# A change to a kernel

A Trainium2 kernel in raw Bass. Each change is traced through the code before it is run; then its result is given, and at the end why.

## The inputs

From the reference program:

~~~python
kernel_name = 'mk_xattn_ffn_d2_seqx_r4_b40b0f'
~~~

The reference program's inputs, by name, type and shape:

~~~text
x: float32 [2, 1024, 256]
ctx_1024: float32 [2, 77, 256]
mask_BxS2_bf1: bool [2, 77]
L0_xattn_Wq: float32 [256, 256]
L0_xattn_bq: float32 [256]
L0_xattn_Wk: float32 [256, 256]
L0_xattn_bk: float32 [256]
L0_xattn_Wv: float32 [256, 256]
L0_xattn_bv: float32 [256]
L0_xattn_Wo: float32 [256, 256]
L0_xattn_bo: float32 [256]
L0_xattn_rk_table: float32 [257, 16]
L0_xattn_rv_table: float32 [257, 16]
L0_ffn_router_weight: float32 [8, 256]
L0_ffn_router_bias: float32 [8]
L0_ffn_gate_up_proj: float32 [8, 256, 1024]
L0_ffn_gate_up_bias: float32 [8, 1024]
L0_ffn_down_proj: float32 [8, 512, 256]
L0_ffn_down_bias: float32 [8, 256]
L1_xattn_ln_x_g: float32 [256]
L1_xattn_ln_x_b: float32 [256]
L1_xattn_ln_l_g: float32 [256]
L1_xattn_ln_l_b: float32 [256]
L1_xattn_qn_g: float32 [64]
L1_xattn_kn_g: float32 [64]
L1_xattn_Wq: float32 [256, 1024]
L1_xattn_Wkv: float32 [256, 2048]
L1_xattn_Wout: float32 [1024, 256]
L1_xattn_bout: float32 [256]
L1_ffn_Wg: float32 [256, 8]
L1_ffn_W1: float32 [8, 256, 1024]
L1_ffn_b1: float32 [8, 1024]
L1_ffn_W2: float32 [8, 1024, 256]
L1_ffn_b2: float32 [8, 256]
~~~

## The kernel

This version passes the check below. Parts that the changes do not touch are left out, as marked.

~~~python
from contextlib import ExitStack, contextmanager
import concourse.bass as bass
from concourse import mybir
import numpy as np
F32 = mybir.dt.float32
F32R = mybir.dt.float32r
BF16 = mybir.dt.bfloat16
I32 = mybir.dt.int32
U32 = mybir.dt.uint32
U8 = mybir.dt.uint8
ALU = mybir.AluOpType
ACT = mybir.ActivationFunctionType
# ... lines 13 to 36 left out
SLOT_COLS = TOPK * TILES
# ... lines 38 to 147 left out
        self.nc, self.I, self.C, self.ident = nc, I, C, ident
# ... lines 149 to 161 left out
        C, I = self.C, self.I
# ... lines 163 to 204 left out
def layer0_attention(nc, I, xres, ident, C):
    with phase(nc) as ctx:
# ... lines 207 to 368 left out
        py = ctx.enter_context(nc.psum_tensor("a0_py", [P, BANK], F32))
# ... lines 370 to 431 left out
        def _(pe):
# ... lines 433 to 473 left out
            def weigh(n):
                i, r, blocks = ROUNDS[n]
                t = value_order[i]
                b = t // (SEQ // P)
                pe.wait_ge(t_out, n + 1)
                if r == 0 and i:
                    pe.wait_ge(o_out, i)
                for j, block_ in enumerate(blocks):
                    if t not in near_tiles:
                        h, heads = first_head[block_], heads_in[block_]
                        ins = nc.tensor.matmul(po[:, h:h + heads, :], probT[:, n % 2, j, :], vpacked[:, block_, b, 0:heads, :],
                                               start=r == 0 and j == 0, stop=True, skip_group_check=True)
                        continue
                    h, c = block_
                    if c is None:
                        rows, rhs, dst = CTX, vones[:, 0, b, h, :], po[:, h, :]
                    else:
                        g, m = divmod(h, GROUP)
                        rows, dst = BAND // 2, po[:, g * GROUP:(g + 1) * GROUP, :]
                        rhs = rv[:, near_tiles.index(t) % NEAR, c, GROUP - 1 - m:2 * GROUP - 1 - m, :]
                    ins = nc.tensor.matmul(dst, probT[0:rows, n % 2, j, :], rhs,
                                           start=r == 0 and j == 0, stop=True, skip_group_check=True)
                ins.then_inc(pt_used, 1)
# ... lines 497 to 514 left out
            for n, (i, r, blocks) in enumerate(ROUNDS):
                if n + 1 < len(ROUNDS):
                    turn(n + 1)
                weigh(n)
# ... lines 519 to 613 left out
def front(nc, name, layer, xres, xn, xnT, ident, lists, constants, constants_loaded, xn_rows, rows_stored, load_constants, load_weights):
    with phase(nc) as ctx:
        sb = lambda n, s, d=F32: ctx.enter_context(nc.sbuf_tensor(f"{name}_{n}", s, d))
        sem = lambda n: nc.alloc_semaphore(f"{name}_{n}")
        Wr, br, iota, lane, before = constants
# ... lines 619 to 647 left out
        part = sb("part", [P, 2, SLOT_COLS], I32)
# ... lines 649 to 723 left out
        def _(dve):
# ... lines 725 to 811 left out
            s.mark(v.tensor_scalar(part[:, 0, :], posi[:, :], P - 1, None, ALU.bitwise_and))
            s.after(v.tensor_scalar(part[:, 1, :], posi[:, :], 7, None, ALU.arith_shift_right))
            s.after(v.tensor_copy(partf[:, :, :], part[:, :, :]))
# ... lines 815 to 854 left out
        py = [ps(f"py{i}", [P, BANK]) for i in range(2)]
# ... lines 856 to 860 left out
        after = follow(ctx, h)
# ... lines 862 to 1029 left out
        self.W, self.w_loaded, self.I = W, w_loaded, I
# ... lines 1031 to 1111 left out
def mixture(nc, I, xres, ident, layer, gates, y_rows, follow, xnT=None):
# ... lines 1113 to 1183 left out
PARTS = [[8, 0, 1, 2], [3, 4, 5, 6, 7]]
PIECES = ["Ka", "Kb", "c", "Qa", "Qb", "Kta", "V0", "Ktb", "V1", "Ktc", "Qta", "Qtb", "V2", "V3"]
FRONT = {0: "Ka", 2: "c", 4: "Qb", 6: "Kta", 8: "Ktb", 10: "Ktc", 12: "Qtb", 14: "V3"}
# ... lines 1187 to 1208 left out
def layer1_attention(nc, I, xres, ident, C, latT, W, w_loaded, gates, y_rows):
    with phase(nc) as outer:
# ... lines 1211 to 1218 left out
        S = SEQ // P
# ... lines 1220 to 1245 left out
        sums, py = slot[0][:, SEQ + P:SEQ + 3 * P], slot[1][:, SEQ + P:SEQ + P + E]
# ... lines 1247 to 1261 left out
        def _(sp):
# ... lines 1263 to 1277 left out
            def spread_queries(pair, k):
                sp.wait_ge(qlow, pair.g * 2 + (k + 1))
                for h in range(2):
                    for part in range(2):
                        sp.dma_start(QHL[part * D1:(part + 1) * D1, pair.parity, h, k * BANK:(k + 1) * BANK].bitcast(F32),
                                     QT[h * D1:(h + 1) * D1, part, k * BANK:(k + 1) * BANK].bitcast(F32)).then_inc(q_spread[k], 16)
# ... lines 1284 to 1358 left out
        def _(pe):
# ... lines 1360 to 1364 left out
            def piece(pair, step):
                k = PIECES.index(step)
                if k or not (isinstance(pair.g, int) and pair.g == 0):
                    before = PIECES[k - 1]
                    owner = pair if k else Pair(pair.g - 1, 0, 0, 0)
                    if before in COPIED:
                        pe.wait_ge(act_freed, count(owner, before, COPIED))
                    else:
                        pe.wait_ge(dve_freed, count(owner, before, SPLIT))
                if k == 0:
                    pe.wait_ge(w_loaded[pair.parity], (pair.g - pair.parity) * 8 + 16)
                if step == "c" and isinstance(pair.g, int) and pair.hp == 0:
                    pe.wait_ge(bridge.stood_in, (pair.b + 1) * 3)
                b, par = pair.b, pair.parity
                ctx = ctxT[:, :, b * CTX:(b + 1) * CTX]
                lo = HALF if step.endswith("b") else 0
                if step == "c":
                    project(side[0:CTX, 0:P], ctx, 1, par)
                    ins = project(side[0:CTX, P:2 * P], ctx, 2, par)
                elif len(step) == 2:
                    first, tiles = (2 * int(step[1]), 2) if step[0] == "V" else (lo, HALF)
                    for j in range(tiles):
                        t = b * S + first + j
                        ins = project(side[:, j * P:(j + 1) * P], latT[:, :, t * P:(t + 1) * P], "QKV".index(step[0]), par)
                else:
                    pe.wait_ge(scaled, pair.g * 2 + (1 if step[0] == "K" else 2))
                    nat = knat if step[0] == "K" else qnat
                    if step == "Ktc":
                        ins = t_.transpose(side[:, 0:CTX], nat[0:CTX, S, :], ident[0:CTX, 0:CTX])
                    else:
                        for j in range(HALF):
                            ins = t_.transpose(side[:, j * P:(j + 1) * P], nat[:, lo + j, :], ident[:, :])
                ins.then_inc(filled, 1)
            def score(pair, u):
                out = slot[u % 2]
                t, h = tile_head(u)
                if u == 0:
                    pe.wait_ge(k_spread, (pair.g + 1) * 192)
                if u % (UNITS // 2) == 0:
                    pe.wait_ge(q_spread[u // (UNITS // 2)], (pair.g + 1) * 64)
                q = QHL[:, pair.parity, h, t * P:(t + 1) * P]
                for lo, hi in ((0, BANK), (BANK, SEQ), (SEQ, W2)):
                    for part in range(2):
                        ins = t_.matmul(out[:, lo:hi], q, KHL[:, pair.parity, h, part, lo:hi],
                                        start=part == 0, stop=part == 1)
                    ins.then_inc(bank_filled, 1)
            def turn(pair, u):
                out = slot[u % 2]
                t_.transpose(out[0:CTX, SEQ:SEQ + P], prob[:, u % 2, SEQ:KEYS], ident[:, :]).then_inc(turned, 1)
                for j in range(S):
                    ins = t_.transpose(out[:, j * P:(j + 1) * P], prob[:, u % 2, j * P:(j + 1) * P], ident[:, :])
                    if j % HALF == HALF - 1:
                        ins.then_inc(turned, 1)
            def weigh(pair, gi, part):
                if part == 0:
                    pe.wait_ge(probT_act, pair.g * UNITS + (gi + 1) * 4)
                    pe.wait_ge(probT_dve, pair.g * UNITS + (gi + 1) * 4)
                    if gi or not (isinstance(pair.g, int) and pair.g == 0):
                        pe.wait_ge(normalised, pair.g * GROUPS + gi)
                    if gi == 0:
                        pe.wait_ge(act_freed, count(pair, "V3", COPIED))
                for j in PARTS[part]:
                    rows = P if j < S else CTX
                    for h in range(2):
                        ins = t_.matmul(po_t[h * D1:(h + 1) * D1, :], V[0:rows, pair.parity, j, h, :], probT[0:rows, gi % 2, j, h, :],
                                        start=j == PARTS[0][0], stop=j == PARTS[-1][-1])
                if part == len(PARTS) - 1:
                    ins.then_inc(weighed, 1)
            def turn_sums(pair, gi):
                pe.wait_ge(widened, pair.g * GROUPS + (gi + 1))
                for t in range(2):
                    ins = t_.transpose(sums[:, t * P:(t + 1) * P],
                                       rwide[:, t, :, :].rearrange("p h d -> p (h d)"), ident[:, :])
                ins.then_inc(r_turned, 1)
            def project_outputs(pair, gi, t):
                if t == 0:
                    pe.wait_ge(normalised, pair.g * GROUPS + (gi + 1))
                t_.matmul(py, OT[:, t * P:(t + 1) * P], Wout[:, bass.ds(pair.hp, 1), :].rearrange("p a n -> p (a n)"),
                          start=True, stop=True).then_inc(y_done, 1)
            start = Pair(0, 0, 0, 0)
            for step in PIECES:
                if step in TILES_BEFORE:
                    bridge.turn(pe, TILES_BEFORE[step])
                    if step[0] == "K" and len(step) == 2:
                        pe.wait_ge(bridge.copied, TILES_BEFORE[step].stop)
                piece(start, step)
            bridge.turn(pe, LAST_TILES)
            pe.wait_ge(bridge.copied, TILES)
            pe.wait_ge(padded, 10)
            score(start, 0)
            score(start, 1)
            pe.wait_ge(w_out_loaded, 32)
            def body(pair):
                after = pair.next()
                for u in range(0, UNITS, 2):
                    one_before, two_before = group_before(pair, u, 1), group_before(pair, u, 2)
                    pe.wait_ge(exped, pair.g * UNITS + (u + 1))
                    if u % 4 == 2 and one_before[0]:
                        turn_sums(*one_before)
                    turn(pair, u)
                    pe.wait_ge(exped, pair.g * UNITS + (u + 2))
                    if two_before[0]:
                        project_outputs(*two_before, u // 2 % 2)
                    turn(pair, u + 1)
                    for k in range(2):
                        nxt = ahead(pair, u + k, 2)
                        if nxt[0]:
                            pe.wait_ge(probT_act, pair.g * UNITS + (u + k + 1))
                            pe.wait_ge(probT_dve, pair.g * UNITS + (u + k + 1))
# ... lines 1474 to 1481 stand in the diff
            last = Pair(BATCH * PAIRS - 1, BATCH - 1, PAIRS - 1, (PAIRS - 1) % 2)
            pe.wait_ge(probT_act, BATCH * PAIRS * UNITS)
            turn_sums(last, GROUPS - 1)
            project_outputs(last, GROUPS - 2, 0)
            for part in range(len(PARTS)):
                weigh(last, GROUPS - 1, part)
            for gi, t in ((GROUPS - 2, 1), (GROUPS - 1, 0), (GROUPS - 1, 1)):
                pe.wait_ge(added, BATCH * PAIRS * GROUPS * 2 - (GROUPS - gi) * 2 + t)
                project_outputs(last, gi, t)
        @block.scalar
        def _(act):
            a_ = nc.scalar
            def piece(pair, step):
                act.wait_ge(filled, count(pair, step, PIECES))
                first = isinstance(pair.g, int) and pair.g == 0
                lo = HALF if step.endswith("b") else 0
                half = side[:, :].rearrange("p (t h d) -> p t h d", h=2, d=D1)
                Vp = V[:, pair.parity]
                K = knat[:, :, :].rearrange("p t (h d) -> p t h d", h=2)
                Q = qnat[:, :, :].rearrange("p t (h d) -> p t h d", h=2)
                if step == "Ka" and first:
                    act.wait_ge(set_up, NSET)
                if step in QUERY_TURNS:
                    k = QUERY_TURNS.index(step)
                    if not first:
                        act.wait_ge(qlow, pair.g * 2 - (1 - k))
                    a_.activation(qgam[:, k, :], side[:, :], ACT.Copy, scale=gamma[:, 0:1]).then_inc(act_freed, 1)
                elif step in ("Ka", "Kb", "Qa", "Qb"):
                    a_.activation((K if step[0] == "K" else Q)[:, lo:lo + HALF], half, ACT.Copy).then_inc(act_freed, 1)
                elif step == "c":
                    a_.activation(K[0:CTX, S], half[0:CTX, 0], ACT.Copy)
                    a_.activation(Vp[0:CTX, S], half[0:CTX, 1], ACT.Identity,
                                  scale=valid[:, pair.b:pair.b + 1]).then_inc(act_freed, 1)
                elif step[0] == "V":
                    lo = 2 * int(step[1])
                    a_.activation(Vp[:, lo:lo + 2], half[:, 0:2], ACT.Copy).then_inc(act_freed, 1)
                else:
                    if step == "Kta" and not first:
                        act.wait_ge(k_spread, pair.g * 192)
                    lo = {"Kta": 0, "Ktb": BANK, "Ktc": SEQ}[step]
                    hi = min(lo + BANK, KEYS)
                    a_.activation(KT[:, 0, lo:hi], side[:, 0:hi - lo], ACT.Copy).then_inc(high, 1)
            def exponentials(pair, u):
                act.wait_ge(peaked, pair.g * UNITS + (u + 1))
                bias = npeak[:, u % 2:u % 2 + 1]
                a_.activation(prob[:, u % 2, 0:SEQ], slot[u % 2][:, 0:SEQ], ACT.Exp, bias=bias, accum_out=latent_sum[:, u % 2:u % 2 + 1])
                a_.activation(prob[:, u % 2, SEQ:KEYS], slot[u % 2][:, SEQ:KEYS], ACT.Exp, bias=bias).then_inc(exped, 1)
            def copy_rest(pair, u):
                one_before, two_before = group_before(pair, u, 1), group_before(pair, u, 2)
                if u % 2 == 1 and two_before[0]:
                    act.wait_ge(added, (two_before[0].g * GROUPS + two_before[1]) * 2 + (u // 2 % 2 + 1))
                if u % 4 == 2 and one_before[0]:
                    act.wait_ge(r_out, one_before[0].g * GROUPS + (one_before[1] + 1))
                act.wait_ge(turned, (pair.g * UNITS + u) * 3 + 3)
                t, h = tile_head(u)
                a_.activation(probT[:, u // 4 % 2, HALF:KT_TILES, h, u % 2 * P:(u % 2 + 1) * P],
                              slot[u % 2][:, HALF * P:KT_TILES * P].rearrange("p (t q) -> p t q", q=P), ACT.Copy).then_inc(probT_act, 1)
            start = Pair(0, 0, 0, 0)
            for step in PIECES:
                if step in TILES_BEFORE:
                    bridge.copy(act, TILES_BEFORE[step])
                piece(start, step)
            bridge.copy(act, LAST_TILES)
            exponentials(start, 0)
            exponentials(start, 1)
            def body(pair):
                after = pair.next()
                for u in range(0, UNITS, 2):
                    copy_rest(pair, u)
                    copy_rest(pair, u + 1)
                    first, second = ahead(pair, u, 2), ahead(pair, u, 3)
                    if first[0]:
                        exponentials(*first)
                    if after and u in FRONT:
                        piece(after, FRONT[u])
                    if second[0]:
                        exponentials(*second)
                    if after and u in BEHIND:
                        piece(after, BEHIND[u])
            all_pairs(act, body)
        @block.vector
        def _(dve):
            v = nc.vector
            for p in range(2):
                for h in range(2):
                    for part in range(2):
                        v.memset(KHL[:, p, h, part, KEYS:W2].bitcast(F32), 0.0).then_inc(padded, 1)
            for i in range(2):
                v.memset(slot[i][:, 2 * BANK:], 0.0).then_inc(padded, 1)
            def peak(pair, u):
                n = (pair.g * UNITS + u) * 3
                part = part_peak[:, u % 2, :]
                for i, (lo, hi, banks) in enumerate(((0, BANK, 1), (BANK, KEYS, 3))):
                    dve.wait_ge(bank_filled, n + banks)
                    v.tensor_reduce(part[:, i:i + 1], slot[u % 2][:, lo:hi], AX.X, ALU.max).then_inc(part_peaked, 1)
                dve.wait_ge(part_peaked, (pair.g * UNITS + u) * 2 + 2)
                v.tensor_reduce(npeak[:, u % 2:u % 2 + 1], part, AX.X, ALU.max, negate=True).then_inc(peaked, 1)
            def piece(pair, step):
                if step in SPLIT:
                    dve.wait_ge(high, count(pair, step, SPLIT))
                    lo = {"Kta": 0, "Ktb": BANK, "Ktc": SEQ}[step]
                    hi = min(lo + BANK, KEYS)
                    v.tensor_tensor(KT[:, 1, lo:hi], side[:, 0:hi - lo], KT[:, 0, lo:hi], ALU.subtract).then_inc(dve_freed, 1)
            def bound(pair, j):
                var = (kvar, qvar)[j]
                dve.wait_ge(summed, pair.g * (2 * FOLDS) + (j + 1) * FOLDS)
                sums = square[:, 0:(KT_TILES, S)[j], :].rearrange("p t (h d) -> p (t h) d", h=2)
                v.tensor_scalar(var[:, :], sums[:, :, 0], D1 * 1e-16, None, ALU.max).then_inc(bounded, 1)
            def copy_first(pair, u):
                dve.wait_ge(turned, (pair.g * UNITS + u) * 3 + 2)
                t, h = tile_head(u)
                v.tensor_copy(probT[:, u // 4 % 2, 0:HALF, h, u % 2 * P:(u % 2 + 1) * P],
                              slot[u % 2][:, 0:HALF * P].rearrange("p (t q) -> p t q", q=P)).then_inc(probT_dve, 1)
            def row_sum(pair, u):
                dve.wait_ge(exped, pair.g * UNITS + (u + 1))
                if u or not (isinstance(pair.g, int) and pair.g == 0):
                    dve.wait_ge(row_summed, pair.g * UNITS + u)
                t, h = tile_head(u)
                v.tensor_tensor_reduce(masked[:, :], prob[:, u % 2, SEQ:KEYS], maskf[:, pair.b, :], 1.0,
                                       latent_sum[:, u % 2:u % 2 + 1], ALU.mult, ALU.add,
                                       accum_out=rsum[:, u // 4 % 2, u % 2, h:h + 1]).then_inc(row_summed, 1)
            def invert(pair, gi):
                r = rsum[:, gi % 2, :, :]
                dve.wait_ge(row_summed, (pair.g * GROUPS + (gi + 1)) * 4)
                v.reciprocal(r, r).then_inc(inverted, 1)
                dve.wait_ge(inverted, pair.g * GROUPS + (gi + 1))
                v.tensor_copy(rwide[:, :, :, :], r.unsqueeze(3).to_broadcast([P, 2, 2, D1])).then_inc(widened, 1)
            def copy_sums(pair, gi):
                dve.wait_ge(r_turned, pair.g * GROUPS + (gi + 1))
                v.tensor_copy(rT[:, :], sums).then_inc(r_out, 1)
            def normalise(pair, gi):
                dve.wait_ge(r_out, pair.g * GROUPS + (gi + 1))
                dve.wait_ge(weighed, pair.g * GROUPS + (gi + 1))
                v.tensor_tensor(OT[:, :], po_t, rT[:, :], ALU.mult).then_inc(normalised, 1)
            def add_outputs(pair, gi, t):
                dve.wait_ge(y_done, (pair.g * GROUPS + gi) * 2 + (t + 1))
                x = xres[:, pair.b * S + 2 * gi + t, :]
                v.tensor_tensor(x, x, py, ALU.add).then_inc(added, 1)
            def lengths(pair, j):
                nat, var, step = ((knat, kvar, "c"), (qnat, qvar, "Qb"))[j]
                sq = square[:, 0:nat.shape[1], :]
                dve.wait_ge(act_freed, count(pair, step, COPIED))
                v.tensor_tensor(sq, nat[:, :, :], nat[:, :, :], ALU.mult).then_inc(squared, 1)
                dve.wait_ge(squared, j + 1)
                v.tensor_reduce(var[:, :], sq.rearrange("p t (h d) -> p (t h) d", h=2), AX.X, ALU.add).then_inc(summed, FOLDS)
                dve.wait_ge(summed, (j + 1) * FOLDS)
                v.tensor_scalar(var[:, :], var[:, :], D1 * 1e-16, None, ALU.max).then_inc(bounded, 1)
            def scale(pair, j):
                nat, inv = ((knat, kinv), (qnat, qinv))[j]
                dve.wait_ge(powered, j + 1)
                x = nat[:, :, :].rearrange("p t (h d) -> p (t h) d", h=2)
                v.tensor_tensor(x, x, inv[:, :].unsqueeze(2).to_broadcast([P, 2 * nat.shape[1], D1]), ALU.mult).then_inc(scaled, 1)
            start = Pair(0, 0, 0, 0)
            for t in range(8):
                if t == 5:
                    for n in range(4):
                        bridge.normalise(dve, n)
                bridge.combine(dve, t)
            bridge.combine(dve, 8)
            for t in range(4, 8):
# ... lines 1642 to 1651 left out
            piece(start, "Kta")
            scale(start, 1)
            bridge.combine(dve, 15)
            piece(start, "Ktb")
            for t in range(12, 16):
                bridge.normalise(dve, t)
            piece(start, "Ktc")
            peak(start, 0)
            peak(start, 1)
            def body(pair):
                after = pair.next()
                for u in range(0, UNITS, 2):
                    one_before, two_before = group_before(pair, u, 1), group_before(pair, u, 2)
                    if u % 4 == 0 and two_before[0]:
                        normalise(*two_before)
                    if u % 4 == 2 and one_before[0]:
                        dve.wait_ge(turned, (pair.g * UNITS + u) * 3 + 1)
                        copy_sums(*one_before)
# ... lines 1670 to 1686 left out
                    if after and u in FRONT:
                        piece(after, FRONT[u])
# ... lines 1689 to 1769 left out
~~~

## The check

Each version is built for the chip and then run in the instruction-level simulator with its race detector on. The run must end, and the outputs must be finite and agree with the reference within bounds. A version can fail by a data race, a semaphore race, a deadlock, NaN or inf, wrong values, a read of memory that it has not written, or a refusal by the build. The simulator fills memory that was never written with NaN and refuses most reads of bytes that still belong to an earlier tile. The race detector takes semaphore waits and drains, with what follows from them, as order. Queue order serves between TensorE's matmuls and transposes, except in the row-tile case below; on another engine it does not order a compute instruction's write after an earlier compute instruction's read, whatever the distance. It also counts as data races, when nothing orders them, two engines on one PSUM bank and 32-partition quadrant, reads included; two matmuls from different row tiles of one tiling mode into one bank and quadrant; and two Pool instructions in which different Q7 cores both read or both write the same 16 partitions, the cores being counted from each operand's start partition. A wait on an engine's compute instruction covers its earlier compute instructions. Most reads of SBUF or PSUM bytes last written under another tensor's name are refused, padding included.

## Change 1, to the kernel above

~~~diff
--- before.py
+++ after.py
@@ -1474,8 +1474,9 @@
                             score(*nxt)
                     if after and u in FRONT:
                         piece(after, FRONT[u])
-                    if one_before[0]:
-                        weigh(*one_before, u // 2 % 2)
+                    if one_before[0] and u % 4 == 2:
+                        for part in range(len(PARTS)):
+                            weigh(*one_before, part)
                     if after and u in BEHIND:
                         piece(after, BEHIND[u])
             all_pairs(pe, body)
~~~

### Trace

1. One hunk, in the TensorE `body(pair)`. Before, each even u with `one_before[0]` issued `weigh(*one_before, u // 2 % 2)`: part 0 at u%4==0, part 1 at u%4==2. Now both parts are issued at u%4==2. Touched: reads of `V[0:rows, pair.parity, j, h, :]` and `probT[.., gi % 2, ..]`, writes of `po_t`, waits on `probT_act`, `probT_dve`, `normalised` and `act_freed`, and the increment of `weighed`. `PARTS` is [8,0,1,2] and [3,4,5,6,7].

2. Trip counts. `row_sum`'s group uses `u // 4`, four units per group; `FRONT` runs to 14 and `invert` waits for four units per group. S is 8 tiles by the `V` steps (V0 to V3, two each) and `tile_head` gives two heads, so UNITS=16, GROUPS=4. `group_before` itself is left out, but its uses in `turn_sums` and the tail fit group u//4−1, going into the previous pair at u=0 and 2.

3. Does moving part 0 later break the accumulation? `start=j == PARTS[0][0]` is j=8, `stop` is j=7. All nine j are still issued in the same order into `po_t`, now with nothing between the parts. `weighed` rises once per group, at the same u as before. The group is intact.

4. Does it block? Group 0: part 0 at u=6 needs `probT_act` and `probT_dve` at 4 for g=0, produced by copies of u=0..3, all turned earlier. Group 1, now at u=10, needs `normalised` >= 1; VectorE's `normalise` of group 0 stands at its u=8 and needs `weighed` 1, given at TensorE's u=6. For group 3 of the previous pair at u=2, `normalised` >= (g-1)*4+3 comes from VectorE's u=0. No cycle; the last body weighs group 2 at u=14 and the tail weighs group 3.

5. Is `probT` overwritten early? Group 0 sits in buffer 0, rewritten by copies of u=8..11. Those wait for `turned` of u=8, which TensorE issues after the weigh at u=6. Matmuls complete in program order, so that `turned` covers the reads. Group 3 of pair g−1 uses buffer 1, rewritten from u=4, after the weigh at u=2. Closed.

6. Is `po_t` rewritten before `normalise` reads it? `if part == 0` still holds the `normalised` wait and part 0 is still called first. Closed by that line.

7. Is `V` safe? It has two parities. In body(g), `after` is g+1, whose parity equals that of g−1. At u=2 the weigh works on group 3 of pair g−1, so it reads `V[.., (g-1)%2, ..]`, the buffer the pieces of g+1 fill. Which pieces write `V`? ScalarE's "c" does: `a_.activation(Vp[0:CTX, S], half[0:CTX, 1], ACT.Identity, ...)`, index j=8. `FRONT` places "c" at u=2.

8. Middle trip g=1, u=2, `after` g=2, parity 0; previous pair 0, parity 0. TensorE issues `piece(after, "c")`, whose last projection increments `filled`, and only then weigh(pair 0, group 3, part 0), whose first matmuls read `V[0:CTX, 0, 8, h, :]`. ScalarE after `copy_rest(2)` and `copy_rest(3)` runs `exponentials`, then `piece(after, "c")`, waiting for `filled` at the count of "c" only. That increment precedes the weigh, so it does not cover it.

9. Does another ScalarE wait cover it? `copy_rest` waits for `turned` of u=2 and 3, `r_out` for `turn_sums` at u=2, and `added` for group 2 of pair 0. `exponentials` of u=4 waits for `peaked`, which needs `score` of u=4, issued before "c". All these TensorE instructions precede the weigh. None waits for `weighed` of group 3, which VectorE consumes at u=4. Conversely the weigh waits on `probT_*` and `normalised`, neither of which follows ScalarE's "c". So the write and the read are unordered.

10. Under the old order part 0 with j=8 stood at u=0, before piece "c", so `filled` covered it: this explains 8 standing first in `PARTS`. The remaining V pieces follow "c" in `PIECES` by several steps and come after u=2; j=0..7 stay safe, since "V0" follows "Kta" at `FRONT` 6.

11. Weighing: one fault, certain as an unordered pair in every body having both a previous and a next pair: ScalarE rewrites context slot 8 of `V` while TensorE may still read it. Values could also be wrong if the write wins, but the race detector should meet the pair first. Forecast: a data race on `V`.

Verdict before the run: it fails with a data race (chance of passing: 4 in 100).

### Result

The version failed with a data race.

~~~text
RaceCondition: Single-core race (core 0)
WRITE(a1_V) without proper synchronization with prior op READ(a1_V) which is PE instruction #2371, but this WRITE is only synchronized with PE instructions through #2370.
Prior Instruction I-6175 :  PE Matmult wait:S[a1_normalised]>=R[PE_tmp_6047] out=[dt.float32@a1_po_set:[[512, 64], [1, 256]]] in=[dt.float32@a1_probT_set+8704:[[9216, 77], [1, 256]], dt.float32@a1_V_set+1024:[[2304, 77], [1, 64]]] start_tensor_calc=True stop_tensor_calc=False tile_size=(128, 64) tile_position=(0, 0) 
Current Instruction I-10112 : ACT Activation out=[dt.float32@a1_V_set+1024:[[2304, 77], [1, 128]]] in=[dt.float32@a1_side_set+128:[[512, 77], [1, 128]], 0, dt.float32@a1_valid_set:[[2, 77], [1, 1]], 0] func=ActivationFunctionType.Identity  update:S[a1_act_freed]++1
~~~

## Trying a fix

Steps 7 to 9 found this fault. I-10112 is ScalarE's "c" write, 77 rows of `a1_V_set+1024`; I-6175 is the slot-8 matmul, PE #2371. Its order reaches #2370, consistent with `filled` from the projection just before. `weigh` must precede `piece(after, "c")`.

~~~diff
--- before.py
+++ after.py
@@ -1473,9 +1473,9 @@
                             pe.wait_ge(probT_dve, pair.g * UNITS + (u + k + 1))
                             score(*nxt)
-                    if after and u in FRONT:
-                        piece(after, FRONT[u])
                     if one_before[0] and u % 4 == 2:
                         for part in range(len(PARTS)):
                             weigh(*one_before, part)
+                    if after and u in FRONT:
+                        piece(after, FRONT[u])
                     if after and u in BEHIND:
                         piece(after, BEHIND[u])
~~~

At u=2 all matmuls of the previous pair's group 3 now stand before the "c" projection, so the `filled` increment that ScalarE awaits covers their reads of `V`. The new risk is a blocked `weigh` holding back the piece. Its `normalised` count comes from VectorE's u=0, or u=4, 8, 12 for the others, and its `probT` counts from earlier copies; none needs this piece. Counts of `filled` and `weighed` stay the same, so a pass is likely. Chance of passing: 93 in 100.

The patched version passed the check.

The pass confirms that the weigh, still merged at u%4==2, can stand before the "c" projection without a race or a block; the patched version was not run on a chip. It cures the fault. The `FRONT` pieces of u=2, 6, 10 and 14 give up being issued ahead of the weigh; the fault concerned only u=2. The printed lines show no second place to mend.

## Why change 1 failed

The deciding rule comes from the code's waits: `filled` covers only TensorE work issued up to the projection that raises it. In the passing kernel part 0 ran at u=0, ahead of "c" at u=2, so `filled` covered the slot-8 read. The Trainium skill (TensorE: Matmul & The Clock Gate) states that matmuls complete in program order.

The Trainium skill's Architecture page calls unsynced access from independent engines a real hazard, so a chip has it too. In TensorE's order only the waits in `weigh` stand between the projection and the read, so timing may hide it (not run).

The trace in hindsight. Steps 8 and 9 decided it.

Step 2 took `group_before` from its uses, since its body is left out; the message's `probT` offset, which lies in buffer 1, fits group 3 and supports that reading. Step 10 placed "V0" after u=2 by `PIECES` order, as `BEHIND` is not printed. Its remark on why 8 stands first in `PARTS` is a plausible guess. The pass of the patched version, with the weigh still merged at u%4==2, supports steps 4 to 6 on blocking, `probT` and `po_t`.

To carry over. When a consumer's matmuls are moved later on TensorE, check each operand whose buffer is refilled: does the semaphore increment that the refill waits for now come before the moved read? Reads issued after that increment are not covered by it, so they need another wait or a place ahead of it.
